# A change to a kernel

A Trainium2 kernel in raw Bass. Each change is traced through the code before it is run; then its result is given, and at the end why.

## The inputs

From the reference program:

~~~python
kernel_name = 'mk_xattn_seq_d4_seqx_r4_8c0454'
~~~

The reference program's inputs, by name, type and shape:

~~~text
x: float32 [32, 256, 256]
ctx_1024: float32 [32, 120, 256]
mask_SxS_ik1: int32 [256, 256]
mask_BxSxS2_bk1: bool [32, 256, 120]
L0_xattn_ln1_g: float32 [256]
L0_xattn_ln1_b: float32 [256]
L0_xattn_ln2_g: float32 [256]
L0_xattn_ln2_b: float32 [256]
L0_xattn_W_attn: float32 [256, 768]
L0_xattn_b_attn: float32 [768]
L0_xattn_W_aproj: float32 [256, 256]
L0_xattn_b_aproj: float32 [256]
L0_xattn_Wq: float32 [256, 256]
L0_xattn_bq: float32 [256]
L0_xattn_Wk: float32 [256, 256]
L0_xattn_bk: float32 [256]
L0_xattn_Wv: float32 [256, 256]
L0_xattn_bv: float32 [256]
L0_xattn_Wcproj: float32 [256, 256]
L0_xattn_bcproj: float32 [256]
L0_xattn_W_fc: float32 [256, 1024]
L0_xattn_b_fc: float32 [1024]
L0_xattn_W_mproj: float32 [1024, 256]
L0_xattn_b_mproj: float32 [256]
L1_xattn_q_w: float32 [256, 256]
L1_xattn_q_b: float32 [256]
L1_xattn_k_w: float32 [256, 256]
L1_xattn_k_b: float32 [256]
L1_xattn_v_w: float32 [256, 256]
L1_xattn_v_b: float32 [256]
L1_xattn_o_w: float32 [256, 256]
L1_xattn_o_b: float32 [256]
L1_xattn_cq_w: float32 [256, 256]
L1_xattn_cq_b: float32 [256]
L1_xattn_ck_w: float32 [256, 256]
L1_xattn_ck_b: float32 [256]
L1_xattn_cv_w: float32 [256, 256]
L1_xattn_cv_b: float32 [256]
L1_xattn_co_w: float32 [256, 256]
L1_xattn_co_b: float32 [256]
L1_xattn_lin1_w: float32 [256, 1024]
L1_xattn_lin1_b: float32 [1024]
L1_xattn_lin2_w: float32 [1024, 256]
L1_xattn_lin2_b: float32 [256]
L1_xattn_ln1_g: float32 [256]
L1_xattn_ln1_b: float32 [256]
L1_xattn_ln2_g: float32 [256]
L1_xattn_ln2_b: float32 [256]
L1_xattn_ln3_g: float32 [256]
L1_xattn_ln3_b: float32 [256]
L2_xattn_wq: float32 [256, 256]
L2_xattn_wk: float32 [256, 256]
L2_xattn_wv: float32 [256, 256]
L2_xattn_wo: float32 [256, 256]
L2_xattn_gamma: float32 [256]
L2_xattn_beta: float32 [256]
L3_xattn_w_q: float32 [256, 1024]
L3_xattn_w_k: float32 [256, 1024]
L3_xattn_w_v: float32 [256, 1024]
L3_xattn_w_fc: float32 [1024, 256]
L3_xattn_ln_gamma: float32 [256]
L3_xattn_ln_beta: float32 [256]
~~~

## The kernel

This version passes the check below. Parts that the changes do not touch are left out, as marked.

~~~python
from contextlib import ExitStack
import concourse.bass as bass
from concourse import mybir
ALU = mybir.AluOpType
ACT = mybir.ActivationFunctionType
AX_X = mybir.AxisListType.X
F32 = mybir.dt.float32
BF16 = mybir.dt.bfloat16
U8 = mybir.dt.uint8
I32 = mybir.dt.int32
P = 128
NB, T, C = 32, 256, 256
S2 = 120
H = 16
D = C // H
D3 = 64
FF = 4 * C
QT = T // P
FT = C // P
PAIR = 2
TURNS = NB // PAIR
HG = 4
G = H // HG
FT3 = H * D3 // P
PARTS = 3
Q_SLOTS = (0, 0, 0, 1, 2, 1)
K_SLOTS = (2, 1, 0, 0, 0, 1)
SLOTS = len(Q_SLOTS)
KS = SLOTS * D
BIG = 2.0 ** 100
GELU_A = 0.044715
GELU_C = (2.0 / 3.141592653589793) ** 0.5
def slots_of(part, slots):
    at = [n for n, x in enumerate(slots) if x == part]
    return slice(at[0], at[-1] + 1, at[1] - at[0] if len(at) > 1 else 1)
def stack_place(h):
    return h % (H // FT) * FT + h // (H // FT)
class Att:
    def __init__(self, key, kind, q, k, v, o, bias="", masked=False, d=D, res="xb", v_bias=None, after=None):
        self.key, self.kind, self.masked, self.d, self.res = key, kind, masked, d, res
        self.q, self.k, self.v, self.o = q, k, v, o
        self.v_bias = v_bias
        self.after = after
        self.cross = kind == "cross"
        self.nk = S2 if self.cross else T
        self.scale = float(d) ** -0.5
    def max_jobs(self):
        jobs = []
        for t in range(QT):
            nk = P if self.kind == "causal" and t == 0 else self.nk
            n = 4 if nk <= P else 2
            for h in range(0, H, n):
                jobs.append((t, list(range(h, h + n)), nk))
        return jobs
    def exp_units(self):
        n = 2 if self.cross else 1
        return [list(range(h, h + n)) for h in range(0, H, n)]
# ... lines 58 to 85 left out
TIMES = {
# ... lines 87 to 95 left out
TAKES = {
# ... lines 97 to 102 left out
LAG = {"denominators": 1200, "normalise3": 3000, "negate_max": 1300, "project_out": 100}
# ... lines 104 to 107 left out
    def start(s):
        (kind, _, key, _, j), _ = left[s][0]
        at = max([usable[s].get(x, 0) for x in TAKES.get(kind, ())] + [0]) + LAG.get(kind, 0)
        if kind == "probs_v":
            at = max(at, usable[s].get(("scores_exp", j), 0))
        if TIMES[kind][0]:
            at = max(at, pe, banks[TIMES[kind][1]][0] if kind != "probs_v" else 0)
        return at
    while left[0] or left[1]:
        s = min((s for s in range(PAIR) if left[s]), key=lambda s: (start(s), -len(left[s])))
        at = start(s)
        step = left[s].pop(0)
        kind, j = step[0][0], step[0][4]
        on_pe, engine, on_engine, then = TIMES[kind]
# ... lines 122 to 134 left out
    def __init__(self, sem, signals, step=1):
        self.sem, self.step = sem, step
        self.tags = [tag for tag, _, _ in signals]
        self.at = {tag: i for i, tag in enumerate(self.tags)}
        self.place = {tag: place for tag, place, _ in signals}
        self.late = [late for _, _, late in signals]
        self.per_turn = step * len(signals)
        self.start = 1 + step * sum(self.late)
        assert len(self.at) == len(signals)
    def same_turn(self, tag):
        return self.place[tag] <= Here.place
    def after(self, turn, tag):
        i = self.at[tag] + 1
        if Here.mode == "first":
            return self.start + (self.step * (i - sum(self.late[:i])) if self.same_turn(tag) else 0)
        if Here.mode == "last" and self.same_turn(tag):
            return 1 + turn * self.per_turn + self.step * sum(self.late[:i])
        return turn * self.per_turn + (1 + self.step * i - (0 if self.same_turn(tag) else self.per_turn))
    def before(self, turn):
        return self.start if Here.mode == "first" else 1 + turn * self.per_turn
def step_signals(u, act):
    kind, s, key, a, j = u
    t = (kind, s, key, j)
    sig = {}
    if kind in ("context", "norm", "turn", "project_q", "project_k", "project_q3", "project_k3", "scores_exp", "ff_in"):
        sig["a"] = [t]
    if kind in ("project_v", "project_v3", "scores_max", "negate_max", "denominators", "normalise", "normalise3", "project_out",
                "ff_out", "mask"):
        sig["d"] = [t]
    if kind == "probs_v":
        heads = a.exp_units()[j]
        per = 8 if a.d == D else 4
        if (heads[-1] + 1) % per == 0:
            sig["o"] = [(kind, s, key, heads[-1] // per)]
        if a.d != D and heads[-1] == H - 1:
            sig["den"] = [t]
    if kind == "stats":
        sig["moments"] = sig["rstd"] = [t]
    if kind == "norm":
        sig["xhat"] = [t]
    if kind in ("norm", "turn", "final") and a.get("xb"):
        sig["xb"] = [t]
    if kind == "final":
        sig["xhat"] = [t]
    if kind in ("project_q", "project_k"):
        sig["hi"] = sig["mid"] = sig["rest"] = sig["lo"] = [t]
    if kind == "negate_max":
        sig["negmax"] = [t]
    if kind == "store":
        sig["store"] = [t]
    links = {"stats": 1, "negate_max": 4, "ff_in": 1 if act == "gelu" else 0}.get(kind, 0)
    sig["dve_step"] = [t + (n,) for n in range(links)]
    scaled = kind in ("norm", "final") and a.get("xb") and a["xb"][0] == "scale"
    sig["pool_step"] = [t] if kind == "stats" or scaled else []
    if kind == "mask":
        sig["mask"] = [t]
    if kind == "ff_mid" and act == "gelu":
        sig["tanh"] = [t]
        sig["ff"] = [t]
    if kind == "ff_in" and act == "gelu":
        sig["poly"] = [t]
    return sig
def run_pass(nc, name, streams, res, act):
    late_from = res["late_from"]
    cut = [u[0] + u[2] for u in streams[1]].index(late_from)
    woven = weave([(u, False) for u in streams[0]],
                  [(u, True) for u in streams[1][cut:]] + [(u, False) for u in streams[1][:cut]])
    units = [u for u, _ in woven]
    late = [x for _, x in woven]
    def steps(mode):
        Here.mode = mode
        for Here.place, u in enumerate(units):
            if mode == "middle" or (mode == "last") == late[Here.place]:
                yield u
    order = {k: [] for k in ("store", "dve_step", "pool_step", "a", "d", "o", "den", "moments", "rstd", "xhat", "xb", "hi", "mid", "rest", "lo", "negmax",
                             "mask", "tanh", "ff", "poly")}
    for place, u in enumerate(units):
        for k, tags in step_signals(u, act).items():
            order[k] += [(tag, place, late[place]) for tag in tags]
    width = 512
    with ExitStack() as ctx:
        def sb(n, shape, dt=F32):
            return ctx.enter_context(nc.sbuf_tensor(f"{name}_{n}", shape, dt))
        def two(n, shape, dt=F32):
            return [sb(f"{n}{s}", shape, dt) for s in range(PAIR)]
        def sem(n):
            return ctx.enter_context(nc.semaphore(f"{name}_{n}"))
        wide = res["wide"]
        x_in = two("x_in", [P, QT, C])
        c_in = two("c_in", [S2, C])
        xb = two("xb", [P, QT, C])
# ... lines 226 to 239 left out
        moments = two("moments", [P, QT, 6])
        meanvar = two("meanvar", [P, QT, 2])
        veps = two("veps", [P, QT])
        rstd = two("rstd", [P, QT])
        rden = two("rden", [P, T])
# ... lines 245 to 254 left out
        ot_n = two("ot_n", [P, G, T])
        qs = [qstack[s][:, :].bitcast(BF16).rearrange("p (h t) -> p h t", h=H) for s in range(PAIR)]
        ks = [{nk: kstack[s][:, 0:H * nk].rearrange("p (h t) -> p h t", h=H) for nk in ([S2] if wide else [S2, T])}
              for s in range(PAIR)]
        def part_cols(s, i, part, nt):
            return parts[s][:, i, part, 0:FT * nt].rearrange("p (f t) -> p f t", f=FT)
        ffh = [qstack[s][:, :].rearrange("p (f t) -> p f t", f=8) for s in range(PAIR)]
        q3 = ffh
        if not wide:
            g32 = [kstack[s][:, :].bitcast(F32).rearrange("p (c x f t) -> p c x f t", c=2, x=2, f=2) for s in range(PAIR)]
        na = 2 if wide else 3
        bank_a = [ctx.enter_context(nc.psum_tensor(f"{name}_bank_a{i}", [P, 512], F32)) for i in range(na)]
        bank_d = [ctx.enter_context(nc.psum_tensor(f"{name}_bank_d{i}", [P, 512], F32)) for i in range(2)]
        bank_o = [ctx.enter_context(nc.psum_tensor(f"{name}_bank_o{i}", [P, 512], F32)) for i in range(3)]
        bank_den = ctx.enter_context(nc.psum_tensor(f"{name}_bank_den", [P, 512], F32)) if wide else None
        rings = {"a": bank_a, "d": bank_d, "o": bank_o, "den": [bank_den]}
        def counts(n, key, step=1):
            return Count(sem(n), order[key], step)
        full = {r: counts(f"{r}_full", r) for r in rings}
        done = {r: counts(f"{r}_done", r) for r in rings}
        a_full, d_full, o_full, den_full = full.values()
        a_done, d_done, o_done, den_done = done.values()
        moments_ready = counts("moments_ready", "moments")
        rstd_ready = counts("rstd_ready", "rstd")
        xhat_ready = counts("xhat_ready", "xhat")
        xb_ready = counts("xb_ready", "xb")
        hi_ready = counts("hi_ready", "hi")
        rest_ready = counts("rest_ready", "rest")
        mid_ready = counts("mid_ready", "mid")
        lo_ready = counts("lo_ready", "lo")
        negmax_ready = counts("negmax_ready", "negmax")
        mask_ready = counts("mask_ready", "mask")
        tanh_ready = counts("tanh_ready", "tanh")
        poly_ready = counts("poly_ready", "poly")
        ff_ready = counts("ff_ready", "ff")
        stacks, spilled = {}, {}
        for s in range(PAIR):
            for w in ("project_q", "project_k"):
                stacks[w, s] = Count(sem(f"stack_{w[-1]}{s}"), [x for x in order["hi"] if x[0][:2] == (w, s)], 16)
                spilled[w, s] = Count(sem(f"spilled_{w[-1]}{s}"), [x for x in order["hi"] if x[0][:2] == (w, s)], 16 * PARTS)
        loaded, per_load = [sem(f"loaded{s}") for s in range(PAIR)], 16 * res["loads"]
        stored = [Count(sem(f"stored{s}"), [x for x in order["store"] if x[0][1] == s], 16) for s in range(PAIR)]
        setup_dma, setup_v, setup_g, settled = sem("setup_dma"), sem("setup_v"), sem("setup_g"), sem("settled")
        dve_step, pool_step = counts("dve_step", "dve_step"), counts("pool_step", "pool_step")
# ... lines 299 to 301 left out
            def __init__(self):
                self.last = {}
            def new(self, count, tag=None):
                if tag is not None and Here.mode == "first" and not count.same_turn(tag):
                    return False
                at = -1 if tag is None else count.at[tag] - (0 if count.same_turn(tag) else len(count.tags))
                if self.last.get(id(count), -1 << 20) >= at:
                    return False
                self.last[id(count)] = at
                return True
        def settle(eng):
            eng.sem_inc(settled, 1)
        def slot_of(r, tag):
            return rings[r][full[r].at[tag] % len(rings[r])]
        @block.sync
        def _(sp):
            w = Seen()
            def load(turn, s):
                sp.dma_start(x_in[s][:, :, :], res["x"](turn, s)).then_inc(loaded[s], 16)
                sp.dma_start(c_in[s][:, :], res["ctx"](turn, s)).then_inc(loaded[s], 16)
                if wide:
                    sp.dma_start(m_in[s][:, :, :], res["mask"](turn, s)).then_inc(loaded[s], 16)
# ... lines 324 to 336 left out
            def body(turn, mode, prefetch=True):
                w.last = {}
                for kind, s, key, a, j in steps(mode):
                    tag = (kind, s, key, j)
                    if kind in ("project_q", "project_k"):
# ... lines 342 to 344 left out
                        if done_before.at[tag]:
                            if w.new(done_before, done_before.tags[done_before.at[tag] - 1]):
                                sp.wait_ge(done_before.sem, done_before.after(turn, done_before.tags[done_before.at[tag] - 1]))
                                sp.sem_inc(settled, 1)
                        else:
# ... lines 350 to 378 left out
                    if kind == "store":
                        if res["final_ln"]:
                            sp.wait_ge(xb_ready.sem, xb_ready.after(turn, ("final", s, "ln3", 0)))
                        else:
                            sp.wait_ge(d_done.sem, d_done.after(turn, ("ff_out", s, "ff", 0)))
                        sp.sem_inc(settled, 1)
                        sp.dma_start(res["out"](turn - 1 if late[Here.place] else turn, s), (xb if wide or res["final_ln"] else xn)[s][:, :, :])\
# ... lines 386 to 397 left out
            def link(ins):
                k[0] += 1
                ins.then_inc(setup_g, 1)
# ... lines 401 to 467 left out
        def _(act_e):
# ... lines 469 to 471 left out
            def affine(out, in_, scale, bias):
                return nc.scalar.activation(out, in_, ACT.Identity, scale=scale, bias=bias)
            def body(turn, mode):
                w.last = {}
                for kind, s, key, a, j in steps(mode):
# ... lines 477 to 510 left out
                    elif kind == "project_k3":
                        for odd in range(2):
                            r = slice(64 * odd, 64 * odd + 64)
                            ins = nc.scalar.activation(kmask3[s][r, 8 * j + odd:8 * j + 8:2, :],
                                                       bank[r, 0:4 * S2].rearrange("p (f t) -> p f t", f=4), ACT.Copy)
                        ins.then_inc(a_done.sem, 1)
                    elif kind == "scores_exp":
                        if a.cross:
# ... lines 519 to 521 left out
                        nc.scalar.activation(probs[s][0:rows, j % 3, 0:n], bank[0:rows, 0:n], ACT.Exp,
                                                              scale=a.scale).then_inc(a_done.sem, 1)
                    elif kind == "probs_v":
                        heads = a.exp_units()[j]
                        per = 8 if a.d == D else 4
                        if (heads[-1] + 1) % per == 0:
                            n = heads[-1] // per
                            ot = (kind, s, key, n)
                            if w.new(o_full, ot):
                                act_e.wait_ge(o_full.sem, o_full.after(turn, ot))
                            nc.scalar.activation(ot_raw[s][:, 512 * n:512 * n + 512],
                                                                  slot_of("o", ot)[:, :], ACT.Copy).then_inc(o_done.sem, 1)
                    elif kind == "ff_in":
                        for f in range(2):
# ... lines 536 to 539 left out
                            else:
# ... lines 541 to 544 left out
                                ins = nc.scalar.activation(g32[s][:, j % 2, 1, f, :], src, ACT.Square, bias=b)
                        ins.then_inc(a_done.sem, 1)
                    elif kind == "ff_mid" and act == "gelu":
                        if w.new(poly_ready, ("ff_in", s, key, j)):
# ... lines 549 to 556 left out
        def _(dve):
# ... lines 558 to 567 left out
            def body(turn, mode):
                w.last = {}
                for kind, s, key, a, j in steps(mode):
                    tag = (kind, s, key, j)
                    if kind == "stats":
# ... lines 573 to 575 left out
                        for t in range(QT):
                            ins = v.bn_stats(moments[s][:, t, :], x[:, t, :])
                        ins.then_inc(dve_step.sem, 1)
                        dve.wait_ge(dve_step.sem, dve_step.after(turn, tag + (0,)))
                        settle(dve)
                        for t in range(QT):
# ... lines 582 to 593 left out
                    elif kind == "mask":
# ... lines 595 to 597 left out
                        if w.new(d_full, tag):
                            dve.wait_ge(d_full.sem, d_full.after(turn, tag))
                        v.tensor_copy(m_cols[s][:, :], slot_of("d", tag)[0:S2, 0:T // 2].bitcast(BF16)).then_inc(d_done.sem, 1)
                    elif kind in ("project_q", "project_k"):
                        i = 0 if kind == "project_q" else 1
# ... lines 603 to 605 left out
                        if w.new(a_done, tag):
                            dve.wait_ge(a_done.sem, a_done.after(turn, tag))
                        v.tensor_copy(pt[0], x32).then_inc(hi_ready.sem, 1)
                        if w.new(hi_ready, tag):
# ... lines 610 to 614 left out
                    elif kind == "project_v":
                        if w.new(d_full, tag):
                            dve.wait_ge(d_full.sem, d_full.after(turn, tag))
                        bank = slot_of("d", tag)
                        kt, rows = (1, S2) if a.cross else (QT, P)
# ... lines 620 to 623 left out
                        else:
                            for t in range(kt):
                                ins = v.tensor_tensor(dst[:, t], src[:, t],
                                                      a.v_bias[0:rows, :].rearrange("p (h d) -> p h d", d=D), ALU.add)
                        ins.then_inc(d_done.sem, 1)
                    elif kind == "project_v3":
                        if w.new(d_full, tag):
                            dve.wait_ge(d_full.sem, d_full.after(turn, tag))
                        v.tensor_copy(v3[s][:, 512 * j:512 * j + 512], slot_of("d", tag)[0:S2, :]).then_inc(d_done.sem, 1)
                    elif kind == "scores_max":
                        t, heads, nk = a.max_jobs()[j]
                        if w.new(d_full, tag):
                            dve.wait_ge(d_full.sem, d_full.after(turn, tag))
                        bank = slot_of("d", tag)
                        v.tensor_reduce(mx[s][:, t, heads[0]:heads[-1] + 1],
                                                         bank[:, 0:len(heads) * nk].rearrange("p (h k) -> p h k", k=nk),
                                                         AX_X, ALU.max).then_inc(d_done.sem, 1)
                    elif kind == "negate_max":
                        lim = 2.0 ** 90 if a.masked == "each" else 3.0e38
                        if w.new(d_done, ("scores_max", s, key, len(a.max_jobs()) - 1)):
                            dve.wait_ge(d_done.sem, d_done.after(turn, ("scores_max", s, key, len(a.max_jobs()) - 1)))
                        pt = nm_parts[s]
                        v.tensor_scalar(nmf[s][:, :, :], mx[s][:, :, :], -1.0, lim, ALU.mult, ALU.min).then_inc(dve_step.sem, 1)
                        dve.wait_ge(dve_step.sem, dve_step.after(turn, tag + (0,)))
                        v.tensor_copy(pt[:, :, 0, :], nmf[s][:, :, :]).then_inc(dve_step.sem, 1)
                        dve.wait_ge(dve_step.sem, dve_step.after(turn, tag + (1,)))
                        v.tensor_tensor(nmf[s][:, :, :], nmf[s][:, :, :], pt[:, :, 0, :], ALU.subtract).then_inc(dve_step.sem, 1)
                        dve.wait_ge(dve_step.sem, dve_step.after(turn, tag + (2,)))
                        v.tensor_copy(pt[:, :, 1, :], nmf[s][:, :, :]).then_inc(dve_step.sem, 1)
                        dve.wait_ge(dve_step.sem, dve_step.after(turn, tag + (3,)))
                        v.tensor_tensor(pt[:, :, 2, :], nmf[s][:, :, :], pt[:, :, 1, :], ALU.subtract).then_inc(negmax_ready.sem, 1)
                        if w.new(d_full, tag):
                            dve.wait_ge(d_full.sem, d_full.after(turn, tag))
                        v.tensor_copy(nm_t[s][0:PARTS * H, :],
                                                       slot_of("d", tag)[0:PARTS * H, 0:T // 2].bitcast(BF16)).then_inc(d_done.sem, 1)
                    elif kind == "probs_v":
                        if tag in den_full.at:
                            if w.new(den_full, tag):
                                dve.wait_ge(den_full.sem, den_full.after(turn, tag))
                            v.reciprocal(rden[s][0:H, :], bank_den[0:H, 0:T]).then_inc(den_done.sem, 1)
                    elif kind == "denominators":
                        if w.new(d_full, tag):
                            dve.wait_ge(d_full.sem, d_full.after(turn, tag))
                        v.reciprocal(rden[s][:, :], slot_of("d", tag)[:, 0:T]).then_inc(d_done.sem, 1)
                    elif kind == "normalise":
                        if w.new(o_done, ("probs_v", s, key, j)):
                            dve.wait_ge(o_done.sem, o_done.after(turn, ("probs_v", s, key, j)))
                        if w.new(d_full, tag):
                            dve.wait_ge(d_full.sem, d_full.after(turn, tag))
                        v.tensor_tensor(ot_n[s][:, 2 * j:2 * j + 2, :], otr[s][:, 2 * j:2 * j + 2, :],
                                        slot_of("d", tag)[:, :].rearrange("p (g t) -> p g t", g=2),
                                        ALU.mult).then_inc(d_done.sem, 1)
                    elif kind == "normalise3":
                        if w.new(o_done, ("probs_v", s, key, j)):
                            dve.wait_ge(o_done.sem, o_done.after(turn, ("probs_v", s, key, j)))
                        if w.new(d_full, tag):
                            dve.wait_ge(d_full.sem, d_full.after(turn, tag))
                        v.tensor_tensor(ot_n3[s][:, 2 * j:2 * j + 2, :],
                                                         ot_raw[s][:, 512 * j:512 * j + 512].rearrange("p (g t) -> p g t", g=2),
                                                         slot_of("d", tag)[:, :].rearrange("p (g t) -> p g t", g=2),
                                                         ALU.mult).then_inc(d_done.sem, 1)
                    elif kind in ("project_out", "ff_out"):
                        if w.new(d_full, tag):
                            dve.wait_ge(d_full.sem, d_full.after(turn, tag))
                        bank = slot_of("d", tag)[:, :].rearrange("p (t c) -> p t c", t=QT)
                        half = kind == "ff_out" and act == "gelu"
                        if kind == "project_out" and a.res == "x_in":
                            other = x_in[s]
                        else:
                            other = xb[s]
                            if w.new(xb_ready, res["xb_for"][s, kind, key]):
                                dve.wait_ge(xb_ready.sem, xb_ready.after(turn, res["xb_for"][s, kind, key]))
                        if not (wide or res["final_ln"]):
                            if w.new(stored[s], stored[s].tags[0]):
# ... lines 698 to 700 left out
                        else:
                            ins = v.tensor_tensor(xn[s][:, :, :], bank, other[:, :, :], ALU.add)
                        ins.then_inc(d_done.sem, 1)
                        if w.new(d_done, tag):
                            dve.wait_ge(d_done.sem, d_done.after(turn, tag))
                    elif kind == "ff_in" and act == "gelu":
                        if w.new(a_done, tag):
                            dve.wait_ge(a_done.sem, a_done.after(turn, tag))
                        x, sq = g32[s][:, j % 2, 0], g32[s][:, j % 2, 1]
                        v.tensor_scalar(sq, sq, GELU_A, 1.0, ALU.mult, ALU.add).then_inc(dve_step.sem, 1)
                        dve.wait_ge(dve_step.sem, dve_step.after(turn, tag + (0,)))
                        v.tensor_tensor(sq, sq, x, ALU.mult).then_inc(poly_ready.sem, 1)
                    elif kind == "ff_mid" and act == "gelu":
# ... lines 714 to 722 left out
        def _(pe):
# ... lines 724 to 729 left out
            def mm(out, lhsT, rhs, first):
                return nc.tensor.matmul(out, lhsT, rhs, start=first, stop=True, skip_group_check=True)
            def body(turn, mode):
                w.last = {}
                def take(r, tag):
                    n = full[r].at[tag]
                    if n < len(rings[r]):
                        if w.new(done[r]):
                            pe.wait_ge(done[r].sem, done[r].before(turn))
                    else:
                        if w.new(done[r], full[r].tags[n - len(rings[r])]):
                            pe.wait_ge(done[r].sem, done[r].after(turn, full[r].tags[n - len(rings[r])]))
                    return slot_of(r, tag)
                for kind, s, key, a, j in steps(mode):
                    tag = (kind, s, key, j)
                    if kind == "context":
                        pe.wait_ge(loaded[s], per_load * turn + per_load)
                        bank = take("a", tag)
                        for f in range(FT):
                            ins = nc.tensor.transpose(bank[:, f * S2:(f + 1) * S2], c_in[s][:, f * P:(f + 1) * P],
                                                      ident[0:S2, 0:S2])
                        ins.then_inc(a_full.sem, 1)
                    elif kind in ("norm", "turn"):
                        if kind == "norm":
# ... lines 754 to 760 left out
                        for f in range(FT):
                            for t in range(QT):
                                ins = nc.tensor.transpose(bank[:, f * T + t * P:f * T + (t + 1) * P],
                                                          x[:, t, f * P:(f + 1) * P], ident[:, :])
                        ins.then_inc(a_full.sem, 1)
                    elif kind == "mask":
                        if w.new(mask_ready, tag):
                            pe.wait_ge(mask_ready.sem, mask_ready.after(turn, tag))
                        bank = take("d", tag)
                        for t in range(QT):
                            ins = nc.tensor.transpose(bank[0:S2, t * P // 2:(t + 1) * P // 2].bitcast(BF16),
                                                      m_rows[s][:, t, :], identb[:, :])
                        ins.then_inc(d_full.sem, 1)
                    elif kind in ("project_q", "project_k", "project_q3", "project_k3", "ff_in"):
                        if kind == "ff_in":
# ... lines 776 to 783 left out
                        if w.new(a_done, (xt[0], s) + xt[1:]):
                            pe.wait_ge(a_done.sem, a_done.after(turn, (xt[0], s) + xt[1:]))
                        bank = take("a", tag)
                        for m, f in enumerate(range(*fs)):
                            for c in range(FT):
                                ins = mm(bank[:, m * nt:(m + 1) * nt], wt[:, c, f * P:(f + 1) * P], x[:, c, 0:nt], c == 0)
                        ins.then_inc(a_full.sem, 1)
                    elif kind in ("project_v", "project_v3"):
                        xt = a.v[2]
                        if w.new(a_done, (xt[0], s) + xt[1:]):
                            pe.wait_ge(a_done.sem, a_done.after(turn, (xt[0], s) + xt[1:]))
                        bank = take("d", tag)
                        if kind == "project_v3":
                            for c in range(FT):
                                ins = mm(bank[0:S2, :], ct[s][:, c, :], a.v[0][:, c, 512 * j:512 * j + 512], c == 0)
                        else:
                            kt, rows = (1, S2) if a.cross else (QT, P)
                            x = (ct if a.cross else ht)[s]
                            for t in range(kt):
                                for c in range(FT):
                                    ins = mm(bank[0:rows, t * C:(t + 1) * C], x[:, c, t * rows:(t + 1) * rows],
                                             a.v[0][:, c, :], c == 0)
                        ins.then_inc(d_full.sem, 1)
                    elif kind == "scores_max":
                        t, heads, nk = a.max_jobs()[j]
# ... lines 809 to 813 left out
                        elif j == 0:
                            if w.new(a_done, ("project_k3", s, key, FT3 // 4 - 1)):
                                pe.wait_ge(a_done.sem, a_done.after(turn, ("project_k3", s, key, FT3 // 4 - 1)))
                            if w.new(a_done, ("project_q3", s, key, FT3 // 2 - 1)):
                                pe.wait_ge(a_done.sem, a_done.after(turn, ("project_q3", s, key, FT3 // 2 - 1)))
                        bank = take("d", tag)
                        if a.d == D:
# ... lines 821 to 835 left out
                        elif a.masked == "each":
# ... lines 837 to 839 left out
                            ins = mm(whole, identb[:, :], m_rows[s][:, t, None, :].broadcast_to((P, n, nk)), False)
                        ins.then_inc(d_full.sem, 1)
                    elif kind == "negate_max":
                        if w.new(negmax_ready, tag):
# ... lines 844 to 846 left out
                        for t in range(QT):
                            ins = nc.tensor.transpose(bank[0:PARTS * H, t * P // 2:(t + 1) * P // 2].bitcast(BF16),
                                                      nm_parts[s][:, t, :, :].rearrange("p a h -> p (a h)"), identb[:, :])
                        ins.then_inc(d_full.sem, 1)
                    elif kind == "scores_exp":
                        if j == 0:
                            if w.new(d_done, ("negate_max", s, key, 0)):
                                pe.wait_ge(d_done.sem, d_done.after(turn, ("negate_max", s, key, 0)))
                            if a.masked == "each":
                                if w.new(d_done, ("mask", s, "mask", 0)):
                                    pe.wait_ge(d_done.sem, d_done.after(turn, ("mask", s, "mask", 0)))
                        bank = take("a", tag)
                        heads = a.exp_units()[j]
# ... lines 860 to 871 left out
                        else:
# ... lines 873 to 880 left out
                            else:
# ... lines 882 to 885 left out
                                if a.masked == "all":
                                    ins = mm(bank[:, :], identb[:, :], res["mask_cols"][:, :, :].rearrange("p k t -> p (k t)"),
                                             False)
                        ins.then_inc(a_full.sem, 1)
                    elif kind == "probs_v":
                        heads = a.exp_units()[j]
                        if w.new(a_done, ("scores_exp", s, key, j)):
                            pe.wait_ge(a_done.sem, a_done.after(turn, ("scores_exp", s, key, j)))
                        if j == 0:
                            vt = "project_v" if a.d == D else "project_v3"
                            if w.new(d_done, (vt, s, key, 0 if a.d == D else 1)):
                                pe.wait_ge(d_done.sem, d_done.after(turn, (vt, s, key, 0 if a.d == D else 1)))
                        for n, h in enumerate(heads):
                            pr = probs[s][:, j % 3, :]
                            if a.d == D:
# ... lines 901 to 905 left out
                                if a.cross:
                                    ins = mm(out, v_aug[s][0:S2, 0, h, :], pr[0:S2, n * T:(n + 1) * T], True)
                                elif a.kind == "causal":
                                    mm(out, v_aug[s][:, 0, h, :], pr[:, 0:T], True)
                                    ins = mm(out[:, P:T], v_aug[s][:, 1, h, :], pr[:, T:T + P], False)
                                else:
                                    for t in range(QT):
                                        ins = mm(out, v_aug[s][:, t, h, :], pr[:, t * T:(t + 1) * T], t == 0)
                                if h % 8 == 7:
                                    ins.then_inc(o_full.sem, 1)
                            else:
                                ot = (kind, s, key, h // 4)
                                if h % 4 == 0:
                                    take("o", ot)
                                if h == 0:
                                    take("den", (kind, s, key, H // 2 - 1))
                                mm(bank_den[0:32, 0:T], res["onehot"][0:S2, 31 - h:63 - h], pr[0:S2, n * T:(n + 1) * T],
                                   h == 0) if h < H - 1 else mm(bank_den[0:32, 0:T], res["onehot"][0:S2, 31 - h:63 - h],
                                          pr[0:S2, n * T:(n + 1) * T], False).then_inc(den_full.sem, 1)
                                half = (h // 2) % 2
                                out = slot_of("o", ot)[64 * (h % 2):64 * (h % 2) + 64, half * T:(half + 1) * T]
                                ins = mm(out, v3[s][:, h * D3:(h + 1) * D3], pr[0:S2, n * T:(n + 1) * T], True)
                                if h % 4 == 3:
                                    ins.then_inc(o_full.sem, 1)
                    elif kind == "denominators":
                        if w.new(o_done, ("probs_v", s, key, 1)):
                            pe.wait_ge(o_done.sem, o_done.after(turn, ("probs_v", s, key, 1)))
                        bank = take("d", tag)
                        for n in range(G):
                            ins = mm(bank[32 * n:32 * n + 32, 0:T], sel_gather[:, :], otr[s][:, n, :], True)
                        ins.then_inc(d_full.sem, 1)
                    elif kind == "normalise":
                        if w.new(d_done, ("denominators", s, key, 0)):
                            pe.wait_ge(d_done.sem, d_done.after(turn, ("denominators", s, key, 0)))
                        bank = take("d", tag)
                        for n in range(2):
                            ins = mm(bank[:, n * T:(n + 1) * T], sel_head[:, 2 * j + n, :], rden[s][:, :], n == 0)
                        ins.then_inc(d_full.sem, 1)
                    elif kind == "normalise3":
                        if j == 0:
                            if w.new(den_done, ("probs_v", s, key, H // 2 - 1)):
                                pe.wait_ge(den_done.sem, den_done.after(turn, ("probs_v", s, key, H // 2 - 1)))
                        bank = take("d", tag)
                        for n in range(2):
                            ins = mm(bank[:, n * T:(n + 1) * T], res["sel_pair"][:, 2 * j + n, :], rden[s][0:H, :], n == 0)
                        ins.then_inc(d_full.sem, 1)
                    elif kind in ("project_out", "ff_out"):
                        if kind == "ff_out":
                            wt, x, n = a["w"], ffh[s], 8
                            if act == "gelu":
                                if w.new(ff_ready, ("ff_mid", s, key, 3)):
                                    pe.wait_ge(ff_ready.sem, ff_ready.after(turn, ("ff_mid", s, key, 3)))
                            else:
                                if w.new(a_done, ("ff_in", s, key, 3)):
                                    pe.wait_ge(a_done.sem, a_done.after(turn, ("ff_in", s, key, 3)))
                        else:
                            wt, n = a.o, (G if a.d == D else FT3)
                            x = ot_n[s] if a.d == D else ot_n3[s]
                            if w.new(d_done, (("normalise", s, key, 1) if a.d == D else ("normalise3", s, key, 3))):
                                pe.wait_ge(d_done.sem, d_done.after(turn, (("normalise", s, key, 1) if a.d == D else ("normalise3", s, key, 3))))
                        bank = take("d", tag)
                        for t in range(QT):
                            for c in range(n):
                                ins = mm(bank[:, t * C:(t + 1) * C], x[:, c, t * P:(t + 1) * P], wt[:, c, :], c == 0)
                        ins.then_inc(d_full.sem, 1)
            body(0, "first")
            with pe.Fori(1, TURNS) as turn:
                body(turn, "middle")
            body(TURNS, "last")
def build(nc, ins, out):
    x1 = nc.dram_tensor("between_0_1", (NB, T, C), F32).ap()
    x2 = nc.dram_tensor("between_1_2", (NB, T, C), F32).ap()
    scratch = nc.dram_tensor("parts", (PAIR, 2, SLOTS, P, FT * T), BF16).ap()
    def rows(t, turn, s):
        v = t.rearrange("(i s) (q p) c -> i s p q c", s=PAIR, p=P)
        return v[turn, s]
    def context(turn, s):
        return ins["ctx_1024"].rearrange("(i s) t c -> i s t c", s=PAIR)[turn, s]
    def common(ctx, name, want):
        def sb(n, shape, dt=F32):
            return ctx.enter_context(nc.sbuf_tensor(f"{name}_{n}", shape, dt))
        r = {"scratch": scratch, "zero": [], "weight_loads": [], "sums": [], "sb": sb, "name": name}
        r["ident"] = sb("ident", [P, P])
        r["identb"] = sb("identb", [P, P], BF16)
        r["sel"] = sb("sel", [P, H, P], BF16)
        r["sel_gather"], r["sel_head"] = sb("sel_gather", [P, 32]), sb("sel_head", [P, G, P])
        r["half"] = sb("half", [P, QT])
        r["zero"].append((r["half"][:, :], -0.5))
        return r
    def weight(r, n, src, width=None):
        k, m = src.shape
        t = r["sb"](n, [P, k // P, m])
        r["weight_loads"].append((t[:, :, :], src.rearrange("(c p) n -> p c n", p=P)))
        return t
    def padded(r, n, src):
        t = r["sb"](n, [P, G, C])
        v = src.rearrange("(g j d) n -> j d g n", j=HG, d=D)
        for j in range(HG):
            r["weight_loads"].append((t[32 * j:32 * j + D, :, :], v[j]))
        r["padded"].append(t)
        return t
    def column(r, n, src):
        k = src.shape[0] // P
        t = r["sb"](n, [P, k])
        r["weight_loads"].append((t[:, :], src.rearrange("(c p) -> p c", p=P)))
        return t
    def spread(r, n, src):
        t = r["sb"](n, [P, C])
        r["weight_loads"].append((t[:, :], src.partition_broadcast(P)))
        return t
    def prepare(r, name):
        with ExitStack() as c:
            zeroed = c.enter_context(nc.semaphore(f"{name}_zeroed"))
            made = c.enter_context(nc.semaphore(f"{name}_made"))
            block = c.enter_context(nc.Block())
            @block.gpsimd
            def _(g):
# ... lines 1023 to 1028 left out
                def select(v, op, fill, base, pattern, mult):
                    nonlocal k
                    nc.gpsimd.affine_select(out=v, in_=v, compare_op=op, fill=fill, base=base, pattern=pattern,
                                            channel_multiplier=mult).then_inc(made, 1)
                    k += 1
                    g.wait_ge(made, k)
# ... lines 1035 to 1045 left out
                if "onehot" in r:
                    nc.gpsimd.memset(r["onehot"][:, 31:32], 1.0).then_inc(made, 1)
                    k += 1
                    select(r["sel_pair"][:, :, :].rearrange("p a (b d) -> p a b d", b=2), ALU.not_equal, 1.0, 0,
                           [[-2, FT3], [-1, 2], [0, D3]], 1)
                g.wait_ge(made, k)
    def xb_tags(streams):
        last, found = {}, {}
        for s in range(PAIR):
            for kind, _, key, a, j in streams[s]:
                if kind in ("norm", "turn", "final") and a.get("xb"):
                    last[s] = (kind, s, key, j)
                if kind in ("project_out", "ff_out"):
                    found[s, kind, key] = last.get(s)
        return found
    with ExitStack() as ctx:
# ... lines 1062 to 1079 left out
        streams = []
# ... lines 1081 to 1088 left out
            u += att_units(s, own, other) + [("stats", s, "ln1", n1, 0), ("norm", s, "ln1", n1, 0)]
            u += att_units(s, other) + [("stats", s, "ln2", n2, 0), ("norm", s, "ln2", n2, 0)]
            f = dict(w=w_fc, b=b_fc, x_tag=("norm", "ln2", 0))
            for j in range(5):
                if j < 4:
                    u.append(("ff_in", s, "ff", f, j))
                if j:
                    u.append(("ff_mid", s, "ff", f, j - 1))
            u += [("ff_out", s, "ff", dict(w=w_mp), 0), ("store", s, "x", None, 0)]
            streams.append(u)
        r.update(wide=False, loads=2, final_ln=False, x=lambda t, s: rows(ins["x"], t, s), ctx=context,
                 out=lambda t, s: rows(x1, t, s), prefetch_at=("project_v", "own"), n_setup=len(r["weight_loads"]),
                 x_readers=lambda s, c: [(c["xhat"], ("norm", s, "ln0", 0)), (c["xb"], ("norm", s, "ln0", 0)),
                                         (c["a"], ("context", s, "ctx", 0))],
                 n_setup_g=len(r["zero"]) + 3 * PAIR, n_setup_v=0, dve_setup=lambda v: [],
                 xb_for=xb_tags(streams), late_from="statsln2")
        run_pass(nc, "l0", streams, r, "gelu")
    with ExitStack() as ctx:
        r = common(ctx, "l1", None)
        r["padded"], sb = [], r["sb"]
        r["selectors"] = []
        i = {k[len("L1_xattn_"):]: v for k, v in ins.items() if k.startswith("L1_")}
        wt = {n: weight(r, n, i[n + "_w"]) for n in ("q", "k", "v", "cq", "ck", "cv")}
        w_o, w_co = padded(r, "w_o", i["o_w"]), padded(r, "w_co", i["co_w"])
        w_1, w_2 = weight(r, "w_1", i["lin1_w"]), weight(r, "w_2", i["lin2_w"])
        col = {n: column(r, "c_" + n, i[n]) for n in ("q_b", "k_b", "cq_b", "ck_b", "lin1_b", "ln1_g", "ln1_b", "ln2_g", "ln2_b")}
        spr = {n: spread(r, "s_" + n, i[n]) for n in ("v_b", "cv_b", "o_b", "co_b", "lin2_b", "ln1_g", "ln1_b", "ln2_g",
                                                      "ln2_b", "ln3_g", "ln3_b")}
        r["sums"] = [(spr["ln1_b"][:, :], spr["ln1_b"][:, :], spr["co_b"][:, :]),
                     (spr["ln2_b"][:, :], spr["ln2_b"][:, :], spr["lin2_b"][:, :])]
        mask_i, mask_j = sb("mask_i", [P, QT, T], I32), sb("mask_j", [P, QT, T], I32)
# ... lines 1120 to 1124 left out
        def masks(v):
            return [v.tensor_scalar(r["mask_rows"][:, :, :], mask_i[:, :, :], 0.0, -BIG, ALU.not_equal, ALU.mult),
                    v.tensor_scalar(r["mask_cols"][:, :, :], mask_j[:, :, :], 0.0, -BIG, ALU.not_equal, ALU.mult)]
        streams = []
# ... lines 1129 to 1144 left out
        r.update(wide=False, loads=2, final_ln=True, x=lambda t, s: rows(x1, t, s), ctx=context,
                 out=lambda t, s: rows(x2, t, s), prefetch_at=("project_v", "own"), n_setup=len(r["weight_loads"]),
                 x_readers=lambda s, c: [(c["xb"], ("turn", s, "in", 0)), (c["a"], ("turn", s, "in", 0)),
                                         (c["a"], ("context", s, "ctx", 0))],
                 n_setup_g=len(r["zero"]) + 3 * PAIR + 2, n_setup_v=2, dve_setup=masks,
                 xb_for=xb_tags(streams), late_from="ff_inff")
        run_pass(nc, "l1", streams, r, "relu")
    with ExitStack() as ctx:
        r = common(ctx, "l2", None)
        r["padded"], sb = [], r["sb"]
        r["onehot"], r["sel_pair"] = sb("onehot", [P, 63]), sb("sel_pair", [H, FT3, P])
# ... lines 1156 to 1164 left out
        streams = []
# ... lines 1166 to 1168 left out
                     res="x_in")
            a3 = Att("three", "cross", (w3["q"], None, h1), (w3["k"], None, c), (w3["v"], None, c), w3["fc"], d=D3)
            n2 = dict(src="xn", eps=1e-5, g=g2, b=b2, xb=("scale", None, g2s, b2s))
            n3 = dict(src="xn", eps=1e-6, xb=("scale", None, g3s, b3s))
            u = [("context", s, "ctx", None, 0), ("turn", s, "in", {}, 0), ("mask", s, "mask", None, 0)]
            u += att_units(s, a2, a3) + [("stats", s, "ln2", n2, 0), ("norm", s, "ln2", n2, 0)]
            u += att_units(s, a3) + [("stats", s, "ln3", n3, 0), ("final", s, "ln3", n3, 0), ("store", s, "x", None, 0)]
            streams.append(u)
        mask = ins["mask_BxSxS2_bk1"].rearrange("(i s) (q p) k -> i s p q k", s=PAIR, p=P)
        r.update(wide=True, loads=3, final_ln=True, x=lambda t, s: rows(x2, t, s), ctx=context,
                 mask=lambda t, s: mask[t, s], out=lambda t, s: rows(out, t, s), prefetch_at=("project_out", "two"),
                 n_setup=len(r["weight_loads"]),
                 x_readers=lambda s, c: [(c["d"], ("project_out", s, "two", 0)), (c["a"], ("turn", s, "in", 0)),
                                         (c["a"], ("context", s, "ctx", 0)), (c["mask"], ("mask", s, "mask", 0))],
                 n_setup_g=len(r["zero"]) + 4 * PAIR, n_setup_v=0, dve_setup=lambda v: [],
                 xb_for=xb_tags(streams), late_from="negate_maxthree")
        run_pass(nc, "l2", streams, r, None)
def kernel(**inputs):
    import numpy as _np
    import concourse.bacc as _bacc
    from concourse import mybir as _mybir
    from concourse.bass_utils import run_bass_kernel_spmd as _run
    nc = _bacc.Bacc("TRN2", target_bir_lowering=False, num_devices=1)
    arrays, aps = {}, {}
    inputs["mask_by_key"] = _np.asarray(inputs["mask_SxS_ik1"]).T
    for part, name in enumerate(("q0", "k0")):
        inputs[f"L0_xattn_{name}"] = _np.asarray(inputs["L0_xattn_W_attn"])[:, part * C:(part + 1) * C]
        inputs[f"L0_xattn_b{name}"] = _np.asarray(inputs["L0_xattn_b_attn"])[part * C:(part + 1) * C]
    for name in ("L0_xattn_q0", "L0_xattn_k0", "L0_xattn_bq0", "L0_xattn_bk0", "L0_xattn_Wq", "L0_xattn_Wk", "L0_xattn_bq",
                 "L0_xattn_bk", "L1_xattn_q_w", "L1_xattn_k_w", "L1_xattn_cq_w", "L1_xattn_ck_w", "L1_xattn_q_b",
                 "L1_xattn_k_b", "L1_xattn_cq_b", "L1_xattn_ck_b", "L2_xattn_wq", "L2_xattn_wk"):
        a = _np.asarray(inputs[name])
        inputs[name] = a.reshape(*a.shape[:-1], FT, H // FT, D).swapaxes(-1, -2).reshape(a.shape)
    for name, a in inputs.items():
        a = _np.ascontiguousarray(a)
        arrays[f"in_{name}"] = a
        aps[name] = nc.dram_tensor(f"in_{name}", a.shape, _mybir.dt.from_np(a.dtype), kind="ExternalInput").ap()
    out = nc.dram_tensor("out_0", (NB, T, C), F32, kind="ExternalOutput").ap()
    build(nc, aps, out)
    r = _run(nc, [arrays], core_ids=[0])
    return r.results[0]["out_0"]
~~~

## The check

Each version is built for the chip and then run in the instruction-level simulator with its race detector on. The run must end, and the outputs must be finite and agree with the reference within bounds. A version can fail by a data race, a semaphore race, a deadlock, NaN or inf, wrong values, a read of memory that it has not written, or a refusal by the build. The simulator fills memory that was never written with NaN and refuses most reads of bytes that still belong to an earlier tile.

## Change 1, to the kernel above

~~~diff
--- before.py
+++ after.py
@@ -167,7 +167,7 @@
         if (heads[-1] + 1) % per == 0:
             sig["o"] = [(kind, s, key, heads[-1] // per)]
         if a.d != D and heads[-1] == H - 1:
-            sig["den"] = [t]
+            sig[f"den{s}"] = [t]
     if kind == "stats":
         sig["moments"] = sig["rstd"] = [t]
     if kind == "norm":
@@ -206,7 +206,7 @@
         for Here.place, u in enumerate(units):
             if mode == "middle" or (mode == "last") == late[Here.place]:
                 yield u
-    order = {k: [] for k in ("store", "dve_step", "pool_step", "a", "d", "o", "den", "moments", "rstd", "xhat", "xb", "hi", "mid", "rest", "lo", "negmax",
+    order = {k: [] for k in ("store", "dve_step", "pool_step", "a", "d", "o", "den0", "den1", "moments", "rstd", "xhat", "xb", "hi", "mid", "rest", "lo", "negmax",
                              "mask", "tanh", "ff", "poly")}
     for place, u in enumerate(units):
         for k, tags in step_signals(u, act).items():
@@ -267,13 +267,14 @@
         bank_d = [ctx.enter_context(nc.psum_tensor(f"{name}_bank_d{i}", [P, 512], F32)) for i in range(2)]
         bank_o = [ctx.enter_context(nc.psum_tensor(f"{name}_bank_o{i}", [P, 512], F32)) for i in range(3)]
         bank_den = ctx.enter_context(nc.psum_tensor(f"{name}_bank_den", [P, 512], F32)) if wide else None
-        rings = {"a": bank_a, "d": bank_d, "o": bank_o, "den": [bank_den]}
+        den_bank = [bank_den[64 * s:64 * s + 32, 0:T] if wide else None for s in range(PAIR)]
+        rings = {"a": bank_a, "d": bank_d, "o": bank_o, "den0": den_bank[0:1], "den1": den_bank[1:2]}
         def counts(n, key, step=1):
             return Count(sem(n), order[key], step)
         full = {r: counts(f"{r}_full", r) for r in rings}
         done = {r: counts(f"{r}_done", r) for r in rings}
-        a_full, d_full, o_full, den_full = full.values()
-        a_done, d_done, o_done, den_done = done.values()
+        a_full, d_full, o_full, *den_full = full.values()
+        a_done, d_done, o_done, *den_done = done.values()
         moments_ready = counts("moments_ready", "moments")
         rstd_ready = counts("rstd_ready", "rstd")
         xhat_ready = counts("xhat_ready", "xhat")
@@ -657,10 +658,10 @@
                         v.tensor_copy(nm_t[s][0:PARTS * H, :],
                                                        slot_of("d", tag)[0:PARTS * H, 0:T // 2].bitcast(BF16)).then_inc(d_done.sem, 1)
                     elif kind == "probs_v":
-                        if tag in den_full.at:
-                            if w.new(den_full, tag):
-                                dve.wait_ge(den_full.sem, den_full.after(turn, tag))
-                            v.reciprocal(rden[s][0:H, :], bank_den[0:H, 0:T]).then_inc(den_done.sem, 1)
+                        if tag in den_full[s].at:
+                            if w.new(den_full[s], tag):
+                                dve.wait_ge(den_full[s].sem, den_full[s].after(turn, tag))
+                            v.reciprocal(rden[s][0:H, :], den_bank[s][0:H, :]).then_inc(den_done[s].sem, 1)
                     elif kind == "denominators":
                         if w.new(d_full, tag):
                             dve.wait_ge(d_full.sem, d_full.after(turn, tag))
@@ -918,10 +919,10 @@
                                 if h % 4 == 0:
                                     take("o", ot)
                                 if h == 0:
-                                    take("den", (kind, s, key, H // 2 - 1))
-                                mm(bank_den[0:32, 0:T], res["onehot"][0:S2, 31 - h:63 - h], pr[0:S2, n * T:(n + 1) * T],
-                                   h == 0) if h < H - 1 else mm(bank_den[0:32, 0:T], res["onehot"][0:S2, 31 - h:63 - h],
-                                          pr[0:S2, n * T:(n + 1) * T], False).then_inc(den_full.sem, 1)
+                                    take(f"den{s}", (kind, s, key, H // 2 - 1))
+                                ins = mm(den_bank[s], res["onehot"][0:S2, 31 - h:63 - h], pr[0:S2, n * T:(n + 1) * T], h == 0)
+                                if h == H - 1:
+                                    ins.then_inc(den_full[s].sem, 1)
                                 half = (h // 2) % 2
                                 out = slot_of("o", ot)[64 * (h % 2):64 * (h % 2) + 64, half * T:(half + 1) * T]
                                 ins = mm(out, v3[s][:, h * D3:(h + 1) * D3], pr[0:S2, n * T:(n + 1) * T], True)
@@ -943,8 +944,8 @@
                         ins.then_inc(d_full.sem, 1)
                     elif kind == "normalise3":
                         if j == 0:
-                            if w.new(den_done, ("probs_v", s, key, H // 2 - 1)):
-                                pe.wait_ge(den_done.sem, den_done.after(turn, ("probs_v", s, key, H // 2 - 1)))
+                            if w.new(den_done[s], ("probs_v", s, key, H // 2 - 1)):
+                                pe.wait_ge(den_done[s].sem, den_done[s].after(turn, ("probs_v", s, key, H // 2 - 1)))
                         bank = take("d", tag)
                         for n in range(2):
                             ins = mm(bank[:, n * T:(n + 1) * T], res["sel_pair"][:, 2 * j + n, :], rden[s][0:H, :], n == 0)
@@ -1101,7 +1102,7 @@
                  x_readers=lambda s, c: [(c["xhat"], ("norm", s, "ln0", 0)), (c["xb"], ("norm", s, "ln0", 0)),
                                          (c["a"], ("context", s, "ctx", 0))],
                  n_setup_g=len(r["zero"]) + 3 * PAIR, n_setup_v=0, dve_setup=lambda v: [],
-                 xb_for=xb_tags(streams), late_from="statsln2")
+                 xb_for=xb_tags(streams), late_from="ff_inff")
         run_pass(nc, "l0", streams, r, "gelu")
     with ExitStack() as ctx:
         r = common(ctx, "l1", None)
@@ -1181,7 +1182,7 @@
                  x_readers=lambda s, c: [(c["d"], ("project_out", s, "two", 0)), (c["a"], ("turn", s, "in", 0)),
                                          (c["a"], ("context", s, "ctx", 0)), (c["mask"], ("mask", s, "mask", 0))],
                  n_setup_g=len(r["zero"]) + 4 * PAIR, n_setup_v=0, dve_setup=lambda v: [],
-                 xb_for=xb_tags(streams), late_from="negate_maxthree")
+                 xb_for=xb_tags(streams), late_from="project_outthree")
         run_pass(nc, "l2", streams, r, None)
 def kernel(**inputs):
     import numpy as _np
~~~

### Trace

1. Hunks in order.
 - `step_signals`: the signal `den` becomes `den0` or `den1`, by stream.
 - `order` gets both keys.
 - Setup: `den_bank` views rows 0:32 and 64:96 of `bank_den`. The rings, `den_full` and `den_done` become pairs.
 - DVE `probs_v`: the reciprocal reads `den_bank[s][0:H, :]` and uses the pair's semaphores.
 - PE `probs_v`: `take(f"den{s}")`, matmuls into `den_bank[s]`, increment at h = 15.
 - `normalise3`: waits on `den_done[s]`.
 - l0: `late_from` goes from `statsln2` to `ff_inff`.
 - l2: it goes from `negate_maxthree` to `project_outthree`.

2. Names and unpacking. `rings` has five keys, a, d, o, den0, den1. `a_full, d_full, o_full, *den_full = full.values()` leaves a list of two Counts, in stream order, and `done` does the same. In l0 and l1 `wide` is false, so `den_bank` is `[None, None]` and each den ring is `[None]`. Their orders are empty, so `tag in den_full[s].at` is false and nothing indexes None. `step_signals` emits `den{s}` only for `a.d != D`, which only l2 has. Two semaphores replaced by four per pass is small against the 256 on the core, of which some are reserved. How the counters get their starting value is in lines left out, so it cannot be checked.

3. Ring values. Is the single slot of each ring reused only after its read? Each of den0 and den1 has one tag per turn, index 0, and `n < len(rings[r])` leads to `before(turn)`. With the new cut the last `probs_v` of `three` lies before `project_out`, so it is not late in stream 1, and `start` is 1 for both. First body: PE waits `den_done >= 1`, and the DVE waits `den_full >= 1 + 1 = 2`. Turn 1: PE waits 2, which the first reciprocal produces, and the DVE waits 3. Turn 64: PE waits 65, DVE 66. The last body (turn 128) issues no `probs_v` of stream 1, because that unit is not late. After the start, the values step by one from one engine each, so no other step can meet them.

4. PE unit. For h = 0..15, `onehot[0:S2, 31-h:63-h]` is 32 columns wide: 31:63 at h = 0 and 16:48 at h = 15. The one at column 31 lands on output row h. The output is 32 partitions by 256 fp32, 1 KiB in one bank. At h = 0 the start flag is set, at 1..15 it is not. The increment is attached to the h = 15 matmul itself. It is in-order completion on PE, so all sixteen have landed when it fires.

5. Can the other stream's start flag erase a partial sum? The streams may now be in `three` together, for example stream 0 at h = 6 when stream 1 issues h = 0. The Trainium skill's PSUM page says that `first_mm` clears bits over the bank times the 32-partition quadrants written, and that setting also acts per quadrant and column. Rows 0:32 are quadrant 0 and rows 64:96 quadrant 2. The two groups share no bit, so stream 0's h = 7 still accumulates. Output starting at 64 picks column tile 64, a legal start. The 120-row operand starts at row 0 for both streams, so both use the same row tile.

6. Bank conflict. Stream 0's reciprocal reads quadrant 0 rows 0:16 while PE may write stream 1's group in the same bank. These are different engines in one bank, now unordered. The skill's PSUM page measures different quadrants of one bank as clean on every execute and puts the collision at bank times quadrant. Partitions 0:16 and 64:96 do not meet, so no collision arises under that rule. A detector that counts whole banks would object; that is a residual doubt.

7. The reciprocal for s = 1 reads PSUM partitions 64:80 and writes `rden[1][0:16, :]`. Input and output start in different quadrants but on 32-partition boundaries. The skill's Vector page treats differing start quadrants as a timing matter, and its hang needs two SBUF inputs; here there is one, in PSUM. The output is fp32 in SBUF. Rows 64:80 were all written: each matmul writes all 32 rows. Legal.

8. `normalise3` reads `rden[s][0:H, :]` after `den_done[s].after(turn, ...)`. The reciprocal unit precedes it in the same stream and is not late, so `same_turn` holds: turn 1 waits 1 + 1 + 1 = 3, reached by that turn's reciprocal. The later `rden` write by `denominators` in the next turn comes after DVE has waited for the `normalise3` fills through `d_full`.

9. The cuts. `u[0] + u[2]` for ("ff_in", 1, "ff") is "ff_inff", present in l0. "project_outthree" depends on `att_units`, left out, but `project_out` with key `three` is a handled kind and `xb_tags` meets it. Moving the cut rotates stream 1: its cyclic order is the same, since the tail is put before the head. Does a late `project_out` read the right `xb`? Its tag is the head's `norm ln2`, later in place, so `after` subtracts `per_turn` and names the previous turn's value. In the last body the third formula gives the same with turn = 128.

10. l0's `ff_in` late: its input tag `norm ln2` is now head, handled by the same subtraction. `store` is still late and writes `turn - 1`. A head `project_out` waits on `stored[1].tags[0]`, earlier in place: in the first body that gives `start` = 17 and at turn 1 gives 1 + 16 + 16 = 33. At turn 1 the first late store has gone out, so 33 is reachable. Prefetch sits at `project_v own` and `project_out two`, both still head.

11. Shared rings under the new weave. Can an o bank be taken before its earlier user has drained? `take` waits on the tag three completions back. If stream 1 kept a bank half filled while stream 0 finished three others, that tag would lie ahead and the wait would name the previous turn. In `three` a bank spans two units. The streams would have to be very uneven, and l1, with nearly aligned streams by its own `ff_inff`, uses the same rule. `weave` is partly left out, so this stays open, without evidence of a failure.

12. Weighing. No printed line shows a fault. The riskiest access is the DVE reciprocal of one quadrant beside PE writes to another quadrant of `bank_den`, closed by `bank_den[64 * s:64 * s + 32, 0:T]` with a separate full/done pair per stream. The remaining risks are a bank-wide conflict check and the o ring under the new weave. The forecast is that the version passes.

Verdict before the run: it passes the check (chance of passing: 77 in 100).

### Result

The version passed the check.

## Why change 1 passed

A near version failed with a data race:

~~~text
PsumBankConflict: PSUM bank conflict (core 0): DVE READ(l2_bank_den) and the earlier PE WRITE(l2_bank_den) both use PSUM bank 7, partitions 0-31, and nothing orders them: the earlier instruction is PE instruction #21873 and engine DVE is only synchronized with PE instructions through #21863.
Prior Instruction I-11032 :  PE Matmult out=[dt.float32@l2_bank_den_set:[[512, 32], [1, 256]]] in=[dt.float32@l2_probs1_set+1024:[[1536, 120], [1, 256]], dt.float32@l2_onehot_set+21:[[63, 120], [1, 32]]] start_tensor_calc=False stop_tensor_calc=True tile_size=(128, 32) tile_position=(0, 0) 
[cut]
~~~

From that version to this one (the hunks that bear on the fault; 2 others are left out):

~~~diff
--- before.py
+++ after.py
@@ -168,5 +168,5 @@
             sig["o"] = [(kind, s, key, heads[-1] // per)]
         if a.d != D and heads[-1] == H - 1:
-            sig["den"] = [t]
+            sig[f"den{s}"] = [t]
     if kind == "stats":
         sig["moments"] = sig["rstd"] = [t]
@@ -268,11 +268,12 @@
         bank_o = [ctx.enter_context(nc.psum_tensor(f"{name}_bank_o{i}", [P, 512], F32)) for i in range(3)]
         bank_den = ctx.enter_context(nc.psum_tensor(f"{name}_bank_den", [P, 512], F32)) if wide else None
-        rings = {"a": bank_a, "d": bank_d, "o": bank_o, "den": [bank_den]}
+        den_bank = [bank_den[64 * s:64 * s + 32, 0:T] if wide else None for s in range(PAIR)]
+        rings = {"a": bank_a, "d": bank_d, "o": bank_o, "den0": den_bank[0:1], "den1": den_bank[1:2]}
         def counts(n, key, step=1):
             return Count(sem(n), order[key], step)
         full = {r: counts(f"{r}_full", r) for r in rings}
         done = {r: counts(f"{r}_done", r) for r in rings}
-        a_full, d_full, o_full, den_full = full.values()
-        a_done, d_done, o_done, den_done = done.values()
+        a_full, d_full, o_full, *den_full = full.values()
+        a_done, d_done, o_done, *den_done = done.values()
         moments_ready = counts("moments_ready", "moments")
         rstd_ready = counts("rstd_ready", "rstd")
@@ -658,8 +659,8 @@
                                                        slot_of("d", tag)[0:PARTS * H, 0:T // 2].bitcast(BF16)).then_inc(d_done.sem, 1)
                     elif kind == "probs_v":
-                        if tag in den_full.at:
-                            if w.new(den_full, tag):
-                                dve.wait_ge(den_full.sem, den_full.after(turn, tag))
-                            v.reciprocal(rden[s][0:H, :], bank_den[0:H, 0:T]).then_inc(den_done.sem, 1)
+                        if tag in den_full[s].at:
+                            if w.new(den_full[s], tag):
+                                dve.wait_ge(den_full[s].sem, den_full[s].after(turn, tag))
+                            v.reciprocal(rden[s][0:H, :], den_bank[s][0:H, :]).then_inc(den_done[s].sem, 1)
                     elif kind == "denominators":
                         if w.new(d_full, tag):
@@ -919,8 +920,8 @@
                                     take("o", ot)
                                 if h == 0:
-                                    take("den", (kind, s, key, H // 2 - 1))
-                                mm(bank_den[0:32, 0:T], res["onehot"][0:S2, 31 - h:63 - h], pr[0:S2, n * T:(n + 1) * T],
-                                   h == 0) if h < H - 1 else mm(bank_den[0:32, 0:T], res["onehot"][0:S2, 31 - h:63 - h],
-                                          pr[0:S2, n * T:(n + 1) * T], False).then_inc(den_full.sem, 1)
+                                    take(f"den{s}", (kind, s, key, H // 2 - 1))
+                                ins = mm(den_bank[s], res["onehot"][0:S2, 31 - h:63 - h], pr[0:S2, n * T:(n + 1) * T], h == 0)
+                                if h == H - 1:
+                                    ins.then_inc(den_full[s].sem, 1)
                                 half = (h // 2) % 2
                                 out = slot_of("o", ot)[64 * (h % 2):64 * (h % 2) + 64, half * T:(half + 1) * T]
~~~

`bank_den` is one PSUM bank. With stream 1 cut at `project_outthree`, both streams can be in `three` together, so their sixteen-matmul denominator groups overlap in time. Two lines keep them apart: `den_bank = [bank_den[64 * s:64 * s + 32, 0:T] if wide else None for s in range(PAIR)]`, and one full/done pair per stream, taken by `take(f"den{s}", ...)`.

The near version had one slot, `bank_den[0:32, 0:T]`. Its `take("den", ...)` orders groups by the place where they end. If stream 1 starts before stream 0 ends, the tag it names is later in place, so no wait for this turn's value is issued and nothing holds it back.

The message shows the result. PE #21873 reads `l2_probs1` and `l2_onehot_set+21`; 31 - h = 21 gives h = 10 of stream 1, while DVE is synchronized only through PE #21863. The DVE read is likely stream 0's reciprocal. Stream 1's `h == 0` start flag would also clear stream 0's bits.

The deciding rule is bank times 32-partition quadrant. The PSUM skill page states it, and the message's "partitions 0-31" agrees. Rows 64 to 95 lie outside. In the original kernel the cut at `negate_maxthree` likely kept the groups apart, but part of `weave` is not printed.

On a chip. No chip run of this version is shown, and a pass in the simulator leaves that open.

The trace in hindsight. The forecast was right. Steps 5 and 6 decided it: separate quadrants of one bank for the bits and for the DVE read. Step 3's values recount correctly for the first body (1 and 2) and for turn 1 (2 and 3). Its turn 64 and last body at turn 128, and step 9's turn = 128, are false: `TURNS = NB // PAIR` is 32 // 2 = 16, so `Fori(1, TURNS)` ends at turn 15, where PE waits 16 and the DVE 17, and the last body has turn = 16. The formulas do not depend on this, so the conclusions of both steps stand. Step 5 is false in its example, "stream 0 at h = 6 when stream 1 issues h = 0": one unit issues heads 6 and 7 back to back, so the other stream can come in only after an odd head, such as 7, with h = 8 next. The pass settles step 6's doubt about a bank-wide check, and step 11's `o` ring for this weave in the simulator only. Steps 2, 9 and 11 leaned on left-out setup, `att_units` and `weave`; step 11's "nearly aligned streams" is a guess.

To carry over. When a change of schedule lets two streams overlap, check each single-slot PSUM accumulator for a group opened before the other ends. Give each stream its own quadrant and its own full/done counts, since a wait on a tag later in place names the previous turn.
